# A change to a kernel

A Trainium2 kernel in raw Bass. Each change is traced through the code before it is run; then its result is given, and at the end why.

## The inputs

From the reference program:

~~~python
kernel_name = 'mk_xattn_ffn_d4_seqx_r8_09b288'
~~~

The reference program's inputs, by name, type and shape:

~~~text
x: float32 [4, 256, 256]
ctx_1024: float32 [4, 512, 128]
mask_BxS2_bf1: bool [4, 512]
L0_xattn_Wq: float32 [256, 256]
L0_xattn_bq: float32 [256]
L0_xattn_Wk: float32 [128, 256]
L0_xattn_bk: float32 [256]
L0_xattn_Wv: float32 [128, 256]
L0_xattn_bv: float32 [256]
L0_xattn_Wkv_dca: float32 [128, 512]
L0_xattn_bkv_dca: float32 [512]
L0_xattn_qn_w: float32 [16]
L0_xattn_qn_b: float32 [16]
L0_xattn_kn_w: float32 [16]
L0_xattn_kn_b: float32 [16]
L0_xattn_kn_dca_w: float32 [16]
L0_xattn_kn_dca_b: float32 [16]
L0_xattn_Wo: float32 [256, 256]
L0_xattn_bo: float32 [256]
L0_ffn_w_gate: float32 [256, 1024]
L0_ffn_w_up: float32 [256, 1024]
L0_ffn_w_down: float32 [1024, 256]
L1_xattn_Wq: float32 [256, 2048]
L1_xattn_Wk: float32 [128, 2048]
L1_xattn_Wv: float32 [128, 2048]
L1_xattn_Wo: float32 [2048, 256]
L1_xattn_gq: float32 [128]
L1_xattn_gk: float32 [128]
L1_ffn_in_gamma: float32 [256]
L1_ffn_in_beta: float32 [256]
L1_ffn_agg_w: float32 [256, 256]
L1_ffn_agg_b: float32 [256]
L1_ffn_pn_gamma: float32 [256]
L1_ffn_pn_beta: float32 [256]
L1_ffn_d1_w: float32 [256, 1024]
L1_ffn_d1_b: float32 [1024]
L1_ffn_d2_w: float32 [1024, 256]
L1_ffn_d2_b: float32 [256]
L1_ffn_bc_w: float32 [256, 256]
L1_ffn_bc_b: float32 [256]
L1_ffn_gate_w: float32 [256, 256]
L1_ffn_gate_b: float32 [256]
L1_ffn_out_gamma: float32 [256]
L1_ffn_out_beta: float32 [256]
L2_xattn_Wq: float32 [256, 2048]
L2_xattn_Wk: float32 [128, 1024]
L2_xattn_Wv: float32 [128, 1024]
L2_xattn_Wo: float32 [2048, 256]
L2_ffn_gate_w: float32 [64, 256]
L2_ffn_experts_w1: float32 [64, 176, 256]
L2_ffn_experts_w2: float32 [64, 256, 176]
L2_ffn_shared_gate_up: float32 [704, 256]
L2_ffn_shared_down: float32 [256, 352]
L3_xattn_Wq: float32 [256, 2048]
L3_xattn_Wk: float32 [128, 1024]
L3_xattn_Wv: float32 [128, 1024]
L3_xattn_Wo: float32 [2048, 256]
L3_ffn_gate_w: float32 [256, 32]
L3_ffn_w_gate: float32 [32, 256, 96]
L3_ffn_w_up: float32 [32, 256, 96]
L3_ffn_w_down: float32 [32, 96, 256]
~~~

## The kernel

This version passes the check below. Parts that the changes do not touch are left out, as marked.

~~~python
from contextlib import ExitStack
import concourse.bass as bass
from concourse import mybir
from concourse.alu_op_type import AluOpType as ALU
ACT = mybir.ActivationFunctionType
AX_X = mybir.AxisListType.X
F32 = mybir.dt.float32
F32R = mybir.dt.float32r
BF16 = mybir.dt.bfloat16
U8 = mybir.dt.uint8
P = 128
BATCH = 4
TOKENS = 1024
TT = TOKENS // P
D = 256
DC = D // P
KEYS = 512
KT = KEYS // P
CW = 128
HEADS = 16
# ... lines 21 to 26 left out
def wait_for(engine, semaphore, count):
    if not isinstance(count, int) or count > 0:
        engine.wait_ge(semaphore, count)
class Stage:
# ... lines 31 to 38 left out
    def sbuf(self, name, shape, dtype=F32):
        return self.stack.enter_context(self.nc.sbuf_tensor(f"{self.name}_{name}", shape, dtype))
# ... lines 41 to 44 left out
    def sem(self, name):
        self.semaphores.append(self.nc.alloc_semaphore(name=f"{self.name}_{name}"))
        return self.semaphores[-1]
    def sems(self, *names):
        return [self.sem(n) for n in names]
    def block(self):
# ... lines 51 to 70 stand in the diff
        self.m, self.dram = m, dram
        self.ctx = st.sbuf("ctx", [P, BATCH * KT, CW])
        self.ctx_t = st.sbuf("ctx_t", [CW, BATCH * KEYS])
        self.loaded, self.high_done = st.sems("ctx_loaded", "ctx_high_done")
    def sync(self, sp):
        sp.dma_start(self.ctx[:], self.dram["ctx"].rearrange("(t p) c -> p t c", p=P)).then_inc(self.loaded, 16)
        sp.dma_start(self.ctx_t[:], self.dram["ctx_t"]).then_inc(self.loaded, 16)
    def piece(self, n):
        m, half = self.m, self.PIECES // 2
        at = slice(n % half * BANK, (n % half + 1) * BANK)
# ... lines 81 to 83 left out
    def keep_high(self, act, n):
        of, high, _ = self.piece(n)
        act.wait_ge(self.loaded, 32)
        act.copy(high, of).then_inc(self.high_done, 1)
    def keep_low(self, dve, n):
        of, high, low = self.piece(n)
        dve.wait_ge(self.high_done, n + 1)
        dve.tensor_tensor(low, of, high.bitcast(F32), ALU.subtract)
class Norm:
    EPS = 1e-5
    SETS = 2
    def __init__(self, st, m, banks, whole=False, parts=False, keep=False):
        self.m, self.banks, self.whole, self.parts, self.keep = m, banks, whole, parts, keep
# ... lines 97 to 102 left out
        (self.stats_done, self.moments_done, self.spread_done, self.rstd_done, self.xn_done, self.turned, self.high_done,
         self.low_done) = st.sems("norm_stats_done", "norm_moments_done", "norm_spread_done", "norm_rstd_done",
                                  "norm_xn_done", "norm_turned", "norm_high_done", "norm_low_done")
        self.kept = self.low_done if parts else self.high_done
    def ready(self, engine):
        engine.wait_ge(self.kept, TT)
# ... lines 109 to 146 left out
    def gpsimd(self, pool):
        for n in range(self.SETS):
            at = slice(self.set_of(n)[0], self.set_of(n)[-1] + 1)
            pool.wait_ge(self.spread_done, n + 1)
            pool.tensor_tensor(self.rstd[:, at], self.spread[:, at], self.m.minus_half[:, at], ALU.pow).then_inc(self.rstd_done, 1)
    def tensor(self, pe, use=None):
        def use_tile(t):
            if use and t >= 0:
                pe.wait_ge(self.high_done, t + 1)
                use(t)
        for t in range(TT):
            pe.wait_ge(self.xn_done, t + 1)
            wait_for(pe, self.kept, t - 1)
            for c in range(DC):
                last = pe.transpose(self.banks[t % 2][:, c * P:(c + 1) * P], self.xn[:, t % self.slots, c * P:(c + 1) * P],
                                    self.m.ident[:])
            last.then_inc(self.turned, 1)
            use_tile(t - 1)
        use_tile(TT - 1)
    def scalar(self, act, after=None):
# ... lines 167 to 174 left out
def rms_stage(nc, m, dram, name, weights):
    sets = HEADS * P // BANK
    per_set = HEADS // sets
    key_tiles = BATCH * KT
# ... lines 179 to 182 left out
    with Stage(nc, m, name) as st:
        wk = st.sbuf("wk", [CW, HEADS * P])
        wq = st.sbuf("wq", [P, DC, HEADS * P])
# ... lines 186 to 197 left out
        turn_bank = st.banks("turn", 2)
        unit_bank = st.banks("unit", 4)
        norm = Norm(st, m, turn_bank, parts=True)
# ... lines 201 to 203 left out
        def set_of(n, k, q):
            kind, g, _ = units[ends[n]]
            count = per_set * (key_tiles if kind == "k" else TT)
            return (k if kind == "k" else q)[:, g * count:(g + 1) * count]
        def sums_of(unit):
            kind, g, t = unit
# ... lines 210 to 212 left out
            def _(sp):
                sp.dma_start(wk[:], dram["wk_all"]).then_inc(k_loaded, 16)
                weights.sync_first(sp)
                for n in range(2):
                    sp.wait_ge(row_kept, n + 1)
                    sp.dma_start(dram["rms"].rearrange("h t p -> (h t) p")[n * P:(n + 1) * P], rms_row[:, n, :]).then_inc(stored, 16)
                sp.wait_ge(stored, 32)
# ... lines 220 to 272 left out
            def _(dve):
                norm.vector(dve)
                def invert(n):
                    dve.wait_ge(root_done, n + 1)
                    dve.reciprocal(set_of(n, k_rms, m.q_rms), set_of(n, k_root, q_root)).then_inc(rms_done, 1)
                for n, unit in enumerate(units):
                    dve.wait_ge(squared, n + 1)
                    dve.tensor_reduce(sums_of(unit), squares[:, n % 4, :].rearrange("p (h d) -> p h d", h=per_set), AX_X,
                                      ALU.add).then_inc(added, 1)
                    if n - 4 in ends:
                        invert(ends.index(n - 4))
                invert(len(ends) - 1)
            @block.gpsimd
            def _(pool):
                pool.memset(eps_columns[:, 0:1], RMS_EPS).then_inc(cleared, 1)
                pool.memset(eps_columns[:, 1:2], RMS_EPS * P).then_inc(cleared, 1)
                norm.gpsimd(pool)
                pool.wait_ge(high_done, 1)
                pool.tensor_tensor(wk_low[:], wk[:], wk_high[:].bitcast(F32), ALU.subtract).then_inc(low_done, 1)
                pool.wait_ge(high_done, 2)
                pool.tensor_tensor(wq_low[:], wq[:], wq_high[:].bitcast(F32), ALU.subtract).then_inc(low_done, 1)
class HeadWeights:
    def __init__(self, st, dram, qk_norm):
        self.dram, self.qk_norm = dram, qk_norm
        self.wq = st.sbuf("wq", [P, 2, D])
# ... lines 298 to 300 left out
        self.loaded = st.sems("w_loaded0", "w_loaded1")
# ... lines 302 to 304 left out
    def load(self, sp, h, g, slot):
        for to, of, n in ((self.wq, "wq", h), (self.wk, "wk", g), (self.wv_t, "wv_t", g), (self.wo, "wo", h)):
# ... lines 307 to 313 left out
class Products:
# ... lines 315 to 318 left out
        self.loaded, self.product_made, self.product_kept = st.sems("p_loaded", "p_product_made", "p_product_kept")
    def sync(self, sp):
        for to, of in self.given:
            sp.dma_start(to[:], of.rearrange("h p n -> p h n")).then_inc(self.loaded, 16)
    def tensor(self, pe, h):
        wq, wk, wv_t, wo = [to for to, _ in self.given]
        if h == 0:
            pe.wait_ge(self.loaded, 16 * len(self.given))
        wait_for(pe, self.product_kept, h + 1 - len(self.banks))
        bank = self.banks[h % len(self.banks)]
        for c in range(DC):
            pe.matmul(bank[:, c * P:(c + 1) * P], wq[:, h, c * P:(c + 1) * P], wk[:, h // 2, :], start=True, stop=True)
        pe.matmul(bank[:, D:2 * D], wv_t[:, h // 2, :], wo[:, h, :], start=True, stop=True).then_inc(self.product_made, 1)
# ... lines 332 to 334 left out
def heads_stage(nc, m, dram, name, qk_norm, made=False):
# ... lines 336 to 343 left out
    with Stage(nc, m, name) as st:
# ... lines 345 to 382 left out
        turn_bank = st.banks("turn", 2)
# ... lines 384 to 396 left out
        set_up, gained, q_scale_done, first_high, a_done = st.sems("set_up", "gained", "q_scale_done", "first_high", "a_done")
# ... lines 398 to 444 left out
        with st.block() as block:
# ... lines 446 to 550 left out
            def _(act):
                def prepare(piece, head):
                    h, turn, slot = head
                    high, _, whole = parts_of[piece]
# ... lines 555 to 595 left out
            def _(dve):
                def prepare(piece, head):
                    h, turn, slot = head
                    if is_head(h, 0):
                        high, low, _ = parts_of[piece]
# ... lines 601 to 614 left out
                def step(pair, k, head, after):
# ... lines 616 to 650 left out
                    if exists(pair, 3):
                        dve.wait_ge(o_high_done, pair - 2)
                        held, of = (k - 3) % 2, (k - 3) % BATCH
                        high = o_high[:, held, :].bitcast(F32)
# ... lines 655 to 674 left out
            def _(pool):
# ... lines 676 to 683 left out
                def prepare(piece, head):
                    h, turn, slot = head
                    if not is_head(h, 0):
                        if made and piece == "a":
                            own, done, count = own_a, a_done, h
                        else:
                            own, done, count = own_high, split_done, parted(h, piece) - n_split
                        high, low, whole = parts_of[piece]
# ... lines 692 to 704 left out
                        pool.tensor_copy(high[at], of).then_inc(own, 1)
                        pool.wait_ge(own, count)
                        if piece not in on_bank:
                            pool.tensor_tensor(second_woken[:], m.ones[:, 0:1], m.ones[:, 0:1], ALU.mult)
                        pool.tensor_tensor(low[at], of, high[at].bitcast(F32), ALU.subtract).then_inc(done, 1)
# ... lines 710 to 716 left out
                if qk_norm:
                    pool.wait_ge(set_up, 1)
# ... lines 719 to 723 left out
H0 = 16
GROUP = 2
GROUPS = HEADS // GROUP
V0 = 32
SHARES = 4
# ... lines 729 to 738 stand in the diff
        wkv_last = st.sbuf("wkv_last", [CW, 2 * D])
        bq = st.sbuf("bq", [P, D])
        bkv = st.sbuf("bkv", [P, 2, 2 * D])
        sums = st.sbuf("sums", [P, 2 * HEADS])
        gain = st.sbuf("gain", [P, 5, H0])
        offset = st.sbuf("offset", [P, 5, H0])
        ctx_t = st.sbuf("ctx_t", [CW, BATCH * KEYS])
        ctx_common = st.sbuf("ctx_common", [CW, BATCH, P])
        ctx_last = st.sbuf("ctx_last", [CW, BATCH, P])
        head = st.sbuf("head", [P, 4, rows, H0])
        squares = st.sbuf("squares", [P, 2, rows, H0])
        variance = st.sbuf("variance", [P, 2, rows])
        root = st.sbuf("root", [P, 2, rows])
        rstd = st.sbuf("rstd", [P, 2, rows])
        eps_column = st.sbuf("eps_column", [P, 1])
# ... lines 754 to 781 stand in the diff
                    sp.dma_start(to[0:common, 4, :], dram[k].partition_broadcast(common)).then_inc(loaded, 16)
# ... lines 783 to 811 stand in the diff
                    if s < steps:
                        act.wait_ge(head_done, s + 1)
                        wait_for(act, variance_done, s - 1)
                        act.activation(squares[:, s % 2, :, :], head[:, s % 4, :, :], ACT.Square).then_inc(squares_done, 1)
                    if s >= 3:
                        split(s - 3)
                    if s < steps:
                        act.wait_ge(variance_done, s + 1)
                        wait_for(act, rstd_done, s - 1)
                        act.activation(root[:, s % 2, :], variance[:, s % 2, :], ACT.Sqrt, bias=eps_column[:],
                                       scale=1.0 / H0).then_inc(root_done, 1)
                    if s >= 4:
                        keep(s - 4)
# ... lines 825 to 848 stand in the diff
                    pool.wait_ge(scaled, s + 1)
                    pool.tensor_tensor(rows_of, rows_of, of_tiles(gain), ALU.mult).then_inc(gained, 1)
                    pool.wait_ge(gained, s + 1)
# ... lines 852 to 892 stand in the diff
            @block.vector
            def _(dve):
                links = 0
                def link(instruction):
                    nonlocal links
# ... lines 898 to 903 stand in the diff
                dve.wait_ge(cleared, 5)
# ... lines 905 to 918 stand in the diff
                                      ALU.mult).then_inc(own, 1)
                links += 2
                dve.wait_ge(own, links)
                dve.memset(sums[:], 0.0).then_inc(centred_done, 1)
                def biased(s):
# ... lines 924 to 941 stand in the diff
                            if n < KT - 1:
                                last = dve.tensor_tensor(m.v0[:, n, of_batch, 0:H0], of, bias, ALU.add)
                                continue
                            for to, kind, part in ((m.v0[:, n, of_batch, 0:H0], is_common, 0),
                                                   (m.v0_last[:, of_batch, 0:H0], is_last, 1)):
                                last = dve.scalar_tensor_tensor(to, of, kind[:], bkv_kept[:, part, :].rearrange(
                                    "p (h d) -> p h d", h=HEADS), ALU.mult, ALU.add)
                        last.then_inc(v_done, 1)
                def added(s):
                    dve.wait_ge(squares_done, s + 1)
                    wait_for(dve, root_done, s - 1)
                    dve.tensor_reduce(variance[:, s % 2, :], squares[:, s % 2, :, :], AX_X, ALU.add).then_inc(variance_done, 1)
                def scale(s):
                    dve.wait_ge(root_done, s + 1)
                    dve.reciprocal(rstd[:, s % 2, :], root[:, s % 2, :]).then_inc(rstd_done, 1)
                    dve.wait_ge(rstd_done, s + 1)
                    h = head[:, s % 4, :, :]
                    dve.tensor_tensor(h, h, per_row(rstd[:, s % 2, :]), ALU.mult).then_inc(scaled, 1)
# ... lines 960 to 968 stand in the diff
                        wait_for(dve, low_done, s - 3)
                        biased(s)
                    if s < steps:
                        added(s)
                    if 1 <= s <= steps:
# ... lines 974 to 979 stand in the diff
    slots = 8
    width = SHARES * H0
    sixteens = KEYS // LAST_KEYS
    with Stage(nc, m, "l0a") as st:
        coarse = st.sbuf("coarse", [P, 2, GROUP, 2, sixteens])
        top = st.sbuf("top", [P, 2, GROUP, 2])
        shift = st.sbuf("shift", [P, 2, 2, P], F32R)
        prob_t = st.sbuf("prob_t", [P, slots, KT, 2 * P])
        o_parts = st.sbuf("o_parts", [P, 2, 2, 2 * P])
        inverse = st.sbuf("inverse", [P, 2, 4, 4])
        scaled = st.sbuf("scaled", [P, 2, 4, 4 * H0])
# ... lines 991 to 995 left out
        (cleared, scores_ready, coarse_done, top_done, shift_high, shift_set, shift_turned, q_shifted, turned_ready, exp_done,
         pv_ready, o_kept, o_turned, inverse_done, o_scaled, added) = st.sems(
# ... lines 998 to 1006 left out
        steps = range(groups + 6)
        with st.block() as block:
            @block.sync
            def _(sp):
                output.load(sp)
                m.issue_repack(sp)
            @block.tensor
            def _(pe):
# ... lines 1015 to 1019 left out
                def turned_scores(g, u):
# ... lines 1021 to 1024 left out
                    for key in range(2):
                        first = (2 * half + key) * P
# ... lines 1027 to 1073 left out
            def _(act):
                for i in steps:
                    g = i - 2
                    for u in range(4):
                        if is_group(g):
                            j, half = u % 2, u // 2
                            if u == 0:
                                wait_for(act, pv_ready, g // 2 - 1)
                            act.wait_ge(turned_ready, 4 * g + u + 1)
                            act.activation(prob_t[:, (2 * g + j) % slots, 2 * half:2 * half + 2, :],
                                           turned_bank[u % 2][:].rearrange("p (n t) -> p n t", n=2), ACT.Exp,
                                           scale=scale).then_inc(exp_done, 1)
                        quad = quad_at(i, 4)
                        if u == 2 and quad is not None:
                            act.wait_ge(pv_ready, quad + 1)
                            wait_for(act, o_turned, quad - 1)
                            act.copy(o_parts[:, quad % 2, :, :], o_bank[:].rearrange("p (n t) -> p n t", n=2)
                                     ).then_inc(o_kept, 1)
# ... lines 1092 to 1154 left out
class OutputWeights:
    def __init__(self, st, m, dram):
        self.dram = dram
# ... lines 1158 to 1160 left out
    def load(self, sp):
        for quad in range(HEADS // 4):
            for h in range(4):
                first = (quad % 2 * 4 + h) * H0
# ... lines 1165 to 1167 left out
def small_output_stage(st, m, output):
    turn_bank = st.banks("turn", 4)
    y_bank = st.banks("y", 4)
    o_t = st.sbuf("o_t", [P, 4, DC, P])
    turned, kept, y_ready, x_added, biased = st.sems("turned", "kept", "y_ready", "x_added", "biased")
# ... lines 1173 to 1194 left out
        def _(act):
            for t in range(TT):
                act.wait_ge(turned, t + 1)
                wait_for(act, y_ready, t - 3)
                act.copy(o_t[:, t % 4, :, :], turn_bank[t % 4][:, 0:D].rearrange("p (c q) -> p c q", c=DC)).then_inc(kept, 1)
        @block.gpsimd
        def _(pool):
            pool.wait_ge(output.bo_loaded, 16)
            for t in range(TT):
                pool.tensor_tensor(m.x[:, t, :], m.x[:, t, :], output.bo[:], ALU.add).then_inc(biased, 1)
        @block.vector
        def _(dve):
            for t in range(TT):
                dve.wait_ge(biased, t + 1)
                dve.wait_ge(y_ready, t + 1)
                dve.tensor_tensor(m.x[:, t, :], m.x[:, t, :], y_bank[t % 4][:, 0:D], ALU.add).then_inc(x_added, 1)
# ... lines 1211 to 1215 left out
        st = stack.enter_context(Stage(nc, m, "l0o"))
# ... lines 1217 to 1243 left out
        kept = st.sbuf("kept", [P, 2, members, fours])
# ... lines 1245 to 1248 left out
        turn_bank = st.banks("turn", 2)
        y_bank = st.banks("y", 2)
        norm = Norm(st, m, turn_bank, parts=True)
# ... lines 1252 to 1266 left out
            def _(sp):
                sp.dma_start(wg[:], dram["w_gate"].rearrange("(c p) n -> p c n", p=P)).then_inc(gate_loaded, 16)
                sp.dma_start(wu[:], dram["w_up"].rearrange("(c p) n -> p c n", p=P)).then_inc(up_loaded, 16)
                rows_of = dram["w_down"].rearrange("(n p e) d -> e p n d", p=P, e=members)
                for e in range(members):
                    sp.dma_start(wd[:, 2 * e:2 * e + 2, :], rows_of[e]).then_inc(down_loaded, 16)
                context.sync(sp)
            @block.gpsimd
            def _(pool):
                norm.gpsimd(pool)
# ... lines 1277 to 1409 left out
def thought_stage(nc, m, dram, of_heads):
    eps = 1e-6
    chunks = HIDDEN1 // P
    B = BATCH
# ... lines 1414 to 1431 left out
        pick = st.sbuf("pick", [B, B, P])
# ... lines 1433 to 1445 left out
        parts = st.sbuf("parts", [P, D])
# ... lines 1447 to 1454 left out
        turn_bank, = st.banks("turn", 1)
# ... lines 1456 to 1462 left out
        norm = Norm(st, m, gate_bank, whole=True, keep=True)
# ... lines 1464 to 1499 left out
            def _(pool):
                pool.memset(rows_t[:], 0.0).then_inc(cleared, 1)
                pool.tensor_copy(to_group[:], m.ident[0:chunks, 0:chunks].rearrange("c (g i a) -> c i g a", g=groups, a=1).broadcast_to(
                    [chunks, span // P, groups, ROWS])).then_inc(cleared, 1)
                norm.gpsimd(pool)
                for n in range(2 + STEPS1):
                    pool.wait_ge(spread_done, n + 1)
                    pool.tensor_tensor(rstd[:], spread[:], m.minus_half[0:B, 0:1], ALU.pow).then_inc(rstd_done, 1)
                pool.wait_ge(said_kept, 2)
                for t in range(TT):
                    pool.wait_ge(gate_done, t + 1)
                    pool.tensor_tensor(gate[:, t, :], gate[:, t, :], said[:, t * B // TT, :], ALU.mult).then_inc(gated, 1)
                for n in range(2):
                    pool.wait_ge(out_spread_done, n + 1)
                    pool.tensor_tensor(out_rstd[:, half(n)], out_spread[:, half(n)], m.minus_half[:, half(n)],
                                       ALU.pow).then_inc(out_rstd_done, 1)
# ... lines 1516 to 1523 left out
                def project(w):
                    for c in range(DC):
                        last = pe.matmul(row_bank[0:B, 0:D], rows_t[:, c, 0:B], w[:, c, :], start=(c == 0), stop=(c == DC - 1))
                    last.then_inc(product_ready, 1)
# ... lines 1528 to 1614 left out
                def link(instruction):
                    nonlocal links
                    links += 1
                    instruction.then_inc(own, 1)
                    dve.wait_ge(own, links)
# ... lines 1620 to 1689 left out
        before = st.sbuf("before", [P, 2, P], BF16)
# ... lines 1691 to 1698 left out
        mask = st.sbuf("mask", [P, TT, experts])
# ... lines 1700 to 1703 left out
        turn_bank = st.banks("turn", 2)
        norm = Norm(st, m, turn_bank, whole=True, parts=True)
        shares = st.sbuf("shares", [experts, TOKENS])
        loaded, logits_ready, own, shifted, exp_done, masked, places_ready, shares_done, turned = st.sems(
            "loaded", "logits_ready", "own", "shifted", "exp_done", "masked", "places_ready", "shares_done", "turned")
# ... lines 1709 to 1714 left out
            def _(sp):
                sp.dma_start(gate_w[:], dram["gate_w"].rearrange("(c p) n -> p c n", p=P)).then_inc(loaded, 16)
                sp.dma_start(before_raw[:], dram["before"]).then_inc(loaded, 16)
                weights.sync_first(sp)
                sp.wait_ge(shares_copied, 2)
                sp.dma_start(dram["shares"][0:experts, :], shares[:]).then_inc(shares_stored, 16)
                sp.wait_ge(shares_stored, 16)
# ... lines 1722 to 1745 left out
            def _(act):
                norm.scalar(act)
                act.wait_ge(shifted, 1)
                act.activation(prob[:, :, 0:experts], logit[:], ACT.Exp).then_inc(exp_done, 1)
                weights.scalar_first(act)
            @block.gpsimd
            def _(pool):
                norm.gpsimd(pool)
                weights.gpsimd_first(pool)
# ... lines 1755 to 1758 left out
                def link(instruction):
                    nonlocal links
                    links += 1
                    instruction.then_inc(own, 1)
                    dve.wait_ge(own, links)
# ... lines 1764 to 1802 left out
class Grouped:
    EXPERTS, WIDTH, CHOSEN, SHARED = 64, 176, 6, 3
# ... lines 1805 to 1807 left out
    W_SLOTS, X_SLOTS, Y_SLOTS = 6, 6, 6
# ... lines 1809 to 1812 left out
def repack_grouped(nc, m, dram):
# ... lines 1814 to 1816 left out
    m.w_rows = nc.dram_tensor("w_rows", (of.EXPERTS, P, of.ROW), F32, kind="Internal").ap()
    m.repacked = nc.alloc_semaphore(name="repacked")
    to = m.w_rows[:, :, 0:DC * of.WIDTH].rearrange("(g e) p (c u) -> e c g p u", e=period, c=DC)
# ... lines 1820 to 1830 left out
        for e, first, tile, at, count in pieces:
# ... lines 1832 to 1846 left out
        for first in firsts:
# ... lines 1848 to 1862 left out
        before = st.sbuf("before", [P, 2, P], BF16)
# ... lines 1864 to 1871 left out
        mask = st.sbuf("mask", [P, TT, experts])
# ... lines 1873 to 1882 left out
        sums = st.sbuf("sums", [P, 2, experts // 2 + experts])
# ... lines 1884 to 1908 left out
        x_t = st.sbuf("x_t", [P, 2, D])
# ... lines 1910 to 1912 left out
        turn_bank = st.banks("turn", 2)
# ... lines 1914 to 1917 left out
        norm = Norm(st, m, turn_bank, whole=True, keep=True)
# ... lines 1919 to 1926 left out
        w_loaded = [st.sem(f"w_loaded{n}") for n in range(of.W_SLOTS)]
        x_loaded = [st.sem(f"x_loaded{n}") for n in range(of.X_SLOTS)]
# ... lines 1929 to 2133 left out
                def link(instruction):
                    nonlocal links
                    links += 1
                    instruction.then_inc(own, 1)
                    dve.wait_ge(own, links)
# ... lines 2139 to 2271 left out
class ExpertWeights:
    SLOTS = 4
# ... lines 2274 to 2276 left out
        self.dram, self.gated, self.shared, self.width = dram, gated, shared, width
        self.raw = st.sbuf("raw", [P, self.SLOTS, width])
        self.high = st.sbuf("high", [P, self.SLOTS, width], F32R)
        self.low = st.sbuf("low", [P, self.SLOTS, width], F32R)
        self.loaded = [st.sem(f"w_loaded{n}") for n in range(self.SLOTS)]
        self.high_done, self.low_done = st.sems("w_high_done", "w_low_done")
    def used(self, is_shared):
        return self.width if self.gated or is_shared else 2 * D
    def load(self, sp, j, slot, is_shared):
# ... lines 2286 to 2290 left out
    def keep_high(self, act, slot, turn, is_shared):
        n = self.used(is_shared)
        before = sum(1 for j in range(self.shared) if j % self.SLOTS == slot)
# ... lines 2294 to 2303 left out
        at = slice(0, self.used(is_shared))
# ... lines 2305 to 2315 left out
def mixture(nc, m, dram, name, experts, width, chosen, capacity, tiles, gated, shared, out=None):
# ... lines 2317 to 2319 left out
        experts_stage(st, m, dram["shares"], weights, width, tiles, gated, shared, out)
def experts_stage(st, m, shares, weights, width, tiles, gated, shared, out):
    halves = TOKENS // BANK
    slots = weights.SLOTS
    high, low = weights.high, weights.low
# ... lines 2325 to 2336 left out
     y_ready, act_kept, dve_kept, turned, x_added, stored) = st.sems(
# ... lines 2338 to 2359 left out
    with st.block() as block:
# ... lines 2361 to 2386 left out
        def _(pe):
# ... lines 2388 to 2394 left out
            def step(j, slot, turn, is_shared):
                first, final = isinstance(j, int) and j == 1, isinstance(j, int) and j == n_tiles
# ... lines 2397 to 2460 left out
        def _(pool):
            def step(j, slot, turn, is_shared):
                if exists(j, 0) and not (isinstance(j, int) and j < weights.FIRST):
                    weights.keep_low(pool, j, slot, is_shared)
            walk(pool, step)
# ... lines 2466 to 2499 left out
class Memory:
    def __init__(self, nc, stack):
        def sbuf(name, shape, dtype=F32):
            return stack.enter_context(nc.sbuf_tensor(name, shape, dtype))
        self.nc = nc
        self.banks = [stack.enter_context(nc.psum_tensor(f"bank{n}", [P, BANK], F32)) for n in range(8)]
        self.used_semaphores = []
        self.x = sbuf("x", [P, TT, D])
        self.ident = sbuf("ident", [P, P])
        self.ones = sbuf("ones", [P, 2])
        self.minus_half = sbuf("minus_half", [P, HEADS])
    def sbuf(self, stack, name, shape, dtype=F32):
        return stack.enter_context(self.nc.sbuf_tensor(name, shape, dtype))
# ... lines 2513 to 2517 left out
    def tokens(self, stack, name, whole, parts, keep, rms):
# ... lines 2519 to 2525 left out
        if rms:
            self.q_rms = self.sbuf(stack, name + "_q_rms", [P, HEADS * TT])
    def small_heads(self, stack):
        self.q0_t = self.sbuf(stack, "q0_t", [P, BATCH * GROUPS, 2 * P], F32R)
        self.k0_t = self.sbuf(stack, "k0_t", [P, BATCH * GROUPS, KEYS], F32R)
        self.v0 = self.sbuf(stack, "v0", [P, KT, BATCH * HEADS, H0 + 1])
        self.v0_last = self.sbuf(stack, "v0_last", [P, BATCH * HEADS, H0 + 1])
    def small_out(self, stack):
        self.o0 = self.sbuf(stack, "o0", [P, TT, D])
CAPACITY3 = 2 * (TOKENS * 8 // 32)
# ... lines 2536 to 2546 stand in the diff
                for stage, *arguments in stages:
                    stage(nc, m, *arguments)
        m.issue_repack = repack_grouped(nc, m, of("l2f_"))
        m.issue_fill = fill_slots(nc, m, dram["x"])
        normed("l0n", (small_attention, of("l0a_")), parts=False)
        m.context(stack)
        normed("l0g", (sparse_ffn_stage, of("l0f_")), whole=False)
        normed("l1n", (heads_stage, of("l1a_"), "l1a", True), whole=False, rms=True)
# ... lines 2555 to 2561 left out
def layouts(i):
# ... lines 2563 to 2573 left out
    ctx = i["ctx_1024"].reshape(BATCH * KEYS, CW)
# ... lines 2575 to 2615 left out
def kernel(**inputs):
# ... lines 2617 to 2621 left out
    dram = {n: nc.dram_tensor(f"in_{n}", v.shape, mybir.dt.from_np(v.dtype), kind="ExternalInput").ap() for n, v in arrays.items()}
    dram["rms"] = nc.dram_tensor("rms", (HEADS, BATCH * KT, P), F32, kind="Internal").ap()
# ... lines 2624 to 2627 left out
~~~

## The check

Each version is built for the chip and then run in the instruction-level simulator with its race detector on. The run must end, and the outputs must be finite and agree with the reference within bounds. A version can fail by a data race, a semaphore race, a deadlock, NaN or inf, wrong values, a read of memory that it has not written, or a refusal by the build. The simulator fills memory that was never written with NaN and refuses most reads of bytes that still belong to an earlier tile.

## Change 1, to the kernel above

~~~diff
--- before.py
+++ after.py
@@ -51,20 +51,6 @@
         if self.m.used_semaphores:
             self.nc.clear_and_free_semaphores(self.m.used_semaphores)
         return self.nc.Block()
-def load_stage(nc, m, dram):
-    with Stage(nc, m, "load") as st:
-        loaded, set_up = st.sems("loaded", "set_up")
-        with st.block() as block:
-            @block.sync
-            def _(sp):
-                sp.dma_start(m.x[:], dram["x"].rearrange("(t p) d -> p t d", p=P)).then_inc(loaded, 16)
-                sp.dma_start(m.ident[:], dram["ident"]).then_inc(loaded, 16)
-                sp.wait_ge(loaded, 32)
-            @block.gpsimd
-            def _(pool):
-                pool.memset(m.minus_half[:], -0.5).then_inc(set_up, 1)
-                pool.memset(m.ones[:], 1.0).then_inc(set_up, 1)
-                pool.wait_ge(set_up, 2)
 class Context:
     PIECES = 2 * BATCH * KEYS // BANK
     def __init__(self, st, m, dram):
@@ -729,10 +715,12 @@
 LAST_KEYS = 16
 def small_project_stage(nc, m, dram):
     steps = (TT + BATCH * KT) // 2
-    query_steps = TT // 2
+    key_steps = BATCH * KT // 2
+    key_tiles = BATCH * KT
+    shared_from = steps - 3
     eps = 1e-6
     rows = 2 * HEADS
-    common, w_loads, gain_loads = P - LAST_KEYS, 7, 12
+    common, kv_loads, q_loads, gain_loads = P - LAST_KEYS, 5, 2, 12
     with Stage(nc, m, "l0p") as st:
         wq = st.sbuf("wq", [P, DC, D])
         wkv = st.sbuf("wkv", [CW, 2 * D])
@@ -754,28 +742,37 @@
         parts = st.sbuf("parts", [P, 2, rows, SHARES, H0], F32R)
         is_last = st.sbuf("is_last", [P, 1])
         is_common = st.sbuf("is_common", [P, 1])
-        minus = st.sbuf("minus", [P, 2, H0])
+        minus = st.sbuf("minus", [P, 3, H0])
         bkv_kept = st.sbuf("bkv_kept", [P, 2, D])
         project_bank = st.banks("project", 4)
         turn_bank = st.banks("turn", 4)
         norm = Norm(st, m, turn_bank[0:2], whole=True)
-        (w_loaded, loaded, ctx_loaded, own, centred_done, cleared, shares_set, projected, head_done, v_done, squares_done,
-         variance_done, root_done, rstd_done, scaled, gained, normed, high_done, low_done, turned, kept, kinds_set) = st.sems(
-            "w_loaded", "loaded", "ctx_loaded", "own", "centred_done", "cleared", "shares_set", "projected", "head_done",
+        (x_loaded, set_up, kv_loaded, q_loaded, loaded, ctx_loaded, own, centred_done, cleared, shares_set, projected, head_done, v_done, squares_done,
+         variance_done, root_done, rstd_done, scaled, gained, normed, high_done, low_done, turned, kept, shared_kept, kinds_set) = st.sems(
+            "x_loaded", "set_up", "kv_loaded", "q_loaded", "loaded", "ctx_loaded", "own", "centred_done", "cleared", "shares_set", "projected", "head_done",
             "v_done", "squares_done", "variance_done", "root_done", "rstd_done", "scaled", "gained", "normed",
-            "high_done", "low_done", "turned", "kept", "kinds_set")
+            "high_done", "low_done", "turned", "kept", "shared_kept", "kinds_set")
+        def kept_place(s, n):
+            to, per_batch, at = (m.k0_t, KT, 2 * s + n // 2) if s < key_steps else (m.q0_t, TT // BATCH, 2 * s + n // 2 - key_tiles)
+            b, tile = divmod(at, per_batch)
+            first = b * GROUPS + n % 2 * (GROUPS // 2)
+            return to[:, first:first + GROUPS // 2, tile * P:(tile + 1) * P]
+        def turned_group(n):
+            return turn_bank[n][:].rearrange("p (g q) -> p g q", g=GROUPS // 2)
+        def act_keeps(s):
+            return 4 if s < shared_from else 2
         def per_row(a):
             return a.rearrange("p (h a) -> p h a", a=1).broadcast_to([P, a.shape[-1], H0])
         with st.block() as block:
             @block.sync
             def _(sp):
-                sp.dma_start(wq[:], dram["wq"].rearrange("(c p) n -> p c n", p=P)).then_inc(w_loaded, 16)
-                sp.dma_start(wkv[:], dram["wkv"]).then_inc(w_loaded, 16)
-                sp.dma_start(wkv_last[:], dram["wkv_last"]).then_inc(w_loaded, 16)
-                sp.dma_start(bq[:], dram["bq"].partition_broadcast(P)).then_inc(w_loaded, 16)
-                sp.dma_start(bkv[:, 0, :], dram["bkv"].partition_broadcast(P)).then_inc(w_loaded, 16)
-                sp.dma_start(bkv[0:common, 1, :], dram["bkv"].partition_broadcast(common)).then_inc(w_loaded, 16)
-                sp.dma_start(bkv[common:P, 1, :], dram["bkv_last"].partition_broadcast(LAST_KEYS)).then_inc(w_loaded, 16)
+                sp.dma_start(wkv[:], dram["wkv"]).then_inc(kv_loaded, 16)
+                sp.dma_start(wkv_last[:], dram["wkv_last"]).then_inc(kv_loaded, 16)
+                sp.dma_start(bkv[:, 0, :], dram["bkv"].partition_broadcast(P)).then_inc(kv_loaded, 16)
+                sp.dma_start(bkv[0:common, 1, :], dram["bkv"].partition_broadcast(common)).then_inc(kv_loaded, 16)
+                sp.dma_start(bkv[common:P, 1, :], dram["bkv_last"].partition_broadcast(LAST_KEYS)).then_inc(kv_loaded, 16)
+                sp.dma_start(wq[:], dram["wq"].rearrange("(c p) n -> p c n", p=P)).then_inc(q_loaded, 16)
+                sp.dma_start(bq[:], dram["bq"].partition_broadcast(P)).then_inc(q_loaded, 16)
                 for to, q, k, last in ((gain, "qn_w", "kn_w", "kn_dca_w"), (offset, "qn_b", "kn_b", "kn_dca_b")):
                     for n, w in enumerate((q, q, k, k)):
                         sp.dma_start(to[:, n, :], dram[w].partition_broadcast(P)).then_inc(loaded, 16)
@@ -783,29 +780,24 @@
                     sp.dma_start(to[common:P, 4, :], dram[last].partition_broadcast(LAST_KEYS)).then_inc(loaded, 16)
             @block.scalar
             def _(act):
+                act.dma_start(m.x[:], dram["x"].rearrange("(t p) d -> p t d", p=P)).then_inc(x_loaded, 16)
                 act.dma_start(ctx_t[:], dram["ctx_t"]).then_inc(ctx_loaded, 16)
+                act.dma_start(m.ident[:], dram["ident"]).then_inc(x_loaded, 16)
                 norm.scalar(act)
                 def split(s):
-                    high = parts[:, s % 2, :, 0:2, :] if s < query_steps else parts[:, s % 2, :, 0:4:2, :]
+                    high = parts[:, s % 2, :, 0:4:2, :] if s < key_steps else parts[:, s % 2, :, 0:2, :]
                     act.wait_ge(normed, s + 1)
                     wait_for(act, turned, s - 1)
-                    if s in (query_steps, query_steps + 1):
+                    if s % key_steps < 2:
                         for j in range(2):
-                            kind = minus[:, int(s % 2 and j), :].rearrange("p (h d) -> p h d", h=1)
+                            kind = minus[:, int(s % 2 and j) if s < key_steps else 2, :].rearrange("p (h d) -> p h d", h=1)
                             act.copy(parts[:, s % 2, j * HEADS:(j + 1) * HEADS, 3, :], kind.broadcast_to([P, HEADS, H0]))
                     act.copy(high, head[:, s % 4, :, :].rearrange("p h (a d) -> p h a d", a=1).broadcast_to(
                         [P, rows, 2, H0])).then_inc(high_done, 1)
                 def keep(s):
-                    act.wait_ge(turned, s + 1)
-                    for j in range(2):
-                        to, per_batch, at = ((m.q0_t, TT // BATCH, 2 * s + j) if s < query_steps else
-                                             (m.k0_t, KT, 2 * s + j - TT))
-                        b, n = divmod(at, per_batch)
-                        for half in range(2):
-                            first = b * GROUPS + half * (GROUPS // 2)
-                            last = act.copy(to[:, first:first + GROUPS // 2, n * P:(n + 1) * P],
-                                            turn_bank[2 * j + half][:].rearrange("p (g q) -> p g q", g=GROUPS // 2))
-                    last.then_inc(kept, 1)
+                    for n in range(act_keeps(s)):
+                        act.wait_ge(turned, 4 * s + n + 1)
+                        act.copy(kept_place(s, n), turned_group(n)).then_inc(kept, 1)
                 act.wait_ge(cleared, 5)
                 act.wait_ge(kinds_set, 3)
                 for s in range(steps + 3):
@@ -825,24 +817,27 @@
                 keep(steps - 1)
             @block.gpsimd
             def _(pool):
+                pool.memset(m.minus_half[:], -0.5).then_inc(set_up, 1)
+                pool.memset(m.ones[:], 1.0).then_inc(set_up, 1)
                 pool.memset(eps_column[:], eps).then_inc(cleared, 1)
                 pool.memset(ctx_common[:], 0.0).then_inc(cleared, 1)
                 pool.memset(ctx_last[:], 0.0).then_inc(cleared, 1)
                 pool.memset(minus[:], 0.0).then_inc(cleared, 1)
                 pool.memset(parts[:, :, :, 3, :].bitcast(F32), 0.0).then_inc(cleared, 1)
-                norm.gpsimd(pool)
                 pool.wait_ge(cleared, 5)
                 pool.wait_ge(ctx_loaded, 16)
                 last_tiles = ctx_t[:].rearrange("c (b n q) -> c b n q", b=BATCH, n=KT)[:, :, KT - 1, :]
                 pool.tensor_copy(ctx_common[:, :, 0:common], last_tiles[:, :, 0:common]).then_inc(shares_set, 1)
                 pool.tensor_copy(ctx_last[:, :, common:P], last_tiles[:, :, common:P]).then_inc(shares_set, 1)
+                pool.wait_ge(set_up, 2)
+                norm.gpsimd(pool)
                 pool.memset(m.v0[:, 0:KT - 1, :, H0], 1.0)
                 pool.wait_ge(kinds_set, 3)
                 for to, kind in ((m.v0[:, KT - 1, :, H0], is_common), (m.v0_last[:, :, H0], is_last)):
                     pool.tensor_copy(to, kind[:].broadcast_to([P, BATCH * HEADS]))
                 pool.wait_ge(loaded, 16 * gain_loads)
                 for s in range(steps):
-                    kind = 0 if s < query_steps else 2 + s % 2
+                    kind = 2 + s % 2 if s < key_steps else 0
                     rows_of = head[:, s % 4, :, :].rearrange("p (t h) d -> p t h d", t=2)
                     def of_tiles(a):
                         return a[:, kind:kind + 2, :].rearrange("p t (a d) -> p t a d", a=1).broadcast_to([P, 2, HEADS, H0])
@@ -852,41 +847,50 @@
                     pool.tensor_tensor(rows_of, rows_of, of_tiles(offset), ALU.add).then_inc(normed, 1)
             @block.tensor
             def _(pe):
-                norm.tensor(pe)
-                norm.ready(pe)
-                pe.wait_ge(centred_done, 1)
-                pe.wait_ge(shares_set, 2)
                 def project(s):
                     wait_for(pe, head_done, s - 1)
-                    if s - 2 >= query_steps:
-                        pe.wait_ge(v_done, s - 1 - query_steps)
+                    if 2 <= s < key_steps + 2:
+                        pe.wait_ge(v_done, s - 1)
+                    if s == key_steps:
+                        pe.wait_ge(centred_done, 2)
                     for j in range(2):
                         i, bank = 2 * s + j, project_bank[s % 2 * 2 + j]
-                        if i < TT:
+                        if i >= key_tiles:
                             for c in range(DC):
-                                last = pe.matmul(bank[:, 0:D], m.x_t[:, c, i * P:(i + 1) * P], wq[:, c, :],
+                                last = pe.matmul(bank[:, 0:D], m.x_t[:, c, (i - key_tiles) * P:(i - key_tiles + 1) * P], wq[:, c, :],
                                                  start=(c == 0), stop=(c == DC - 1))
-                        elif (i - TT) % KT == KT - 1:
-                            b = (i - TT) // KT
-                            pe.matmul(bank[:], ctx_common[:, b, :], wkv[:], start=True, stop=False)
-                            last = pe.matmul(bank[:], ctx_last[:, b, :], wkv_last[:], start=False, stop=True)
+                        elif i % KT == KT - 1:
+                            if i == KT - 1:
+                                pe.wait_ge(shares_set, 2)
+                            pe.matmul(bank[:], ctx_common[:, i // KT, :], wkv[:], start=True, stop=False)
+                            last = pe.matmul(bank[:], ctx_last[:, i // KT, :], wkv_last[:], start=False, stop=True)
                         else:
-                            last = pe.matmul(bank[:], ctx_t[:, (i - TT) * P:(i - TT + 1) * P], wkv[:], start=True, stop=True)
+                            last = pe.matmul(bank[:], ctx_t[:, i * P:(i + 1) * P], wkv[:], start=True, stop=True)
                     last.then_inc(projected, 1)
                 def turn(s):
                     pe.wait_ge(low_done, s + 1)
-                    wait_for(pe, kept, s)
                     heads = 2 * GROUPS // 4 * GROUP
                     for n in range(4):
+                        if s:
+                            if n < act_keeps(s - 1):
+                                pe.wait_ge(kept, sum(act_keeps(u) for u in range(s - 1)) + n + 1)
+                            else:
+                                pe.wait_ge(shared_kept, 2 * (s - 1 - shared_from) + n - 1)
                         for g in range(GROUPS // 2):
                             first = n * heads + g * GROUP
                             last = pe.transpose(turn_bank[n][:, g * P:(g + 1) * P],
                                                 parts[:, s % 2, first:first + GROUP, :, :].bitcast(F32).rearrange(
                                                     "p h a d -> p (h a d)"), m.ident[:])
-                    last.then_inc(turned, 1)
+                        last.then_inc(turned, 1)
+                pe.wait_ge(ctx_loaded, 16)
+                pe.wait_ge(centred_done, 1)
                 project(0)
+                project(1)
+                pe.wait_ge(x_loaded, 32)
+                norm.tensor(pe)
+                norm.ready(pe)
                 for s in range(steps + 3):
-                    if s + 1 < steps:
+                    if 1 <= s and s + 1 < steps:
                         project(s + 1)
                     if s >= 3:
                         turn(s - 3)
@@ -898,6 +902,16 @@
                     links += 1
                     instruction.then_inc(own, 1)
                     dve.wait_ge(own, links)
+                def centre(w):
+                    n = w.shape[1]
+                    link(dve.tensor_reduce(sums[:, 0:n], w, AX_X, ALU.add))
+                    link(dve.scalar_tensor_tensor(w, per_row(sums[:, 0:n]), -1.0 / H0, w, ALU.mult, ALU.add))
+                dve.wait_ge(kv_loaded, 16 * kv_loads)
+                for w in (wkv[:], wkv_last[:], bkv[:, 0, :], bkv[:, 1, :]):
+                    centre(w.rearrange("p (h a d) -> p h a d", h=HEADS, a=2)[:, :, 0, :])
+                dve.memset(sums[:], 0.0).then_inc(centred_done, 1)
+                dve.wait_ge(centred_done, 1)
+                dve.wait_ge(x_loaded, 32)
                 norm.vector(dve)
                 link(dve.tensor_reduce(is_last[:], m.ident[:, common:P], AX_X, ALU.add))
                 link(dve.tensor_scalar(is_common[:], is_last[:], -1.0, 1.0, ALU.mult, ALU.add))
@@ -905,14 +919,9 @@
                 dve.memset(minus[:, 0, 0:2], -1.0).then_inc(kinds_set, 1)
                 for at, kind in ((slice(0, 2), is_common), (slice(2, 4), is_last)):
                     dve.tensor_scalar(minus[:, 1, at], kind[:].broadcast_to([P, 2]), -1.0, None, ALU.mult).then_inc(kinds_set, 1)
-                dve.wait_ge(w_loaded, 16 * w_loads)
-                for w in [wq[:].rearrange("p c (h d) -> p (c h) d", d=H0), bq[:].rearrange("p (h d) -> p h d", d=H0)] + [
-                        w.rearrange("p (h a d) -> p h a d", h=HEADS, a=2)[:, :, 0, :]
-                        for w in (wkv[:], wkv_last[:], bkv[:, 0, :], bkv[:, 1, :])]:
-                    n = w.shape[1]
-                    link(dve.tensor_reduce(sums[:, 0:n], w, AX_X, ALU.add))
-                    last = dve.scalar_tensor_tensor(w, per_row(sums[:, 0:n]), -1.0 / H0, w, ALU.mult, ALU.add)
-                    link(last)
+                dve.wait_ge(q_loaded, 16 * q_loads)
+                centre(wq[:].rearrange("p c (h d) -> p (c h) d", d=H0))
+                centre(bq[:].rearrange("p (h d) -> p h d", d=H0))
                 for n, kind in enumerate((is_common, is_last)):
                     dve.tensor_scalar(bkv_kept[:, n, :].rearrange("p (h d) -> p h d", h=HEADS),
                                       bkv[:, 1, :].rearrange("p (h a d) -> p h a d", h=HEADS, a=2)[:, :, 1, :], kind[:], None,
@@ -924,18 +933,18 @@
                     for j in range(2):
                         i, bank = 2 * s + j, project_bank[s % 2 * 2 + j]
                         to = head[:, s % 4, j * HEADS:(j + 1) * HEADS, :]
-                        if i < TT:
+                        if i >= key_tiles:
                             last = dve.tensor_tensor(to, bank[:, 0:D].rearrange("p (h d) -> p h d", h=HEADS),
                                                      bq[:].rearrange("p (h d) -> p h d", h=HEADS), ALU.add)
                         else:
                             kinds = [a.rearrange("p (h a d) -> p h a d", h=HEADS, a=2)
-                                     for a in (bank[:], bkv[:, int((i - TT) % KT == KT - 1), :])]
+                                     for a in (bank[:], bkv[:, int(i % KT == KT - 1), :])]
                             last = dve.tensor_tensor(to, kinds[0][:, :, 0, :], kinds[1][:, :, 0, :], ALU.add)
                     last.then_inc(head_done, 1)
-                    if s >= query_steps:
+                    if s < key_steps:
                         for j in range(2):
                             i, bank = 2 * s + j, project_bank[s % 2 * 2 + j]
-                            b, n = divmod(i - TT, KT)
+                            b, n = divmod(i, KT)
                             of_batch = slice(b * HEADS, (b + 1) * HEADS)
                             of, bias = (a.rearrange("p (h a d) -> p h a d", h=HEADS, a=2)[:, :, 1, :]
                                         for a in (bank[:], bkv[:, 0, :]))
@@ -960,9 +969,13 @@
                 def split(s):
                     dve.wait_ge(high_done, s + 1)
                     of = parts[:, s % 2, :, :, :]
-                    low = 2 if s < query_steps else 1
+                    low = 1 if s < key_steps else 2
                     dve.tensor_tensor(of[:, :, low, :], head[:, s % 4, :, :], of[:, :, 0, :].bitcast(F32),
                                       ALU.subtract).then_inc(low_done, 1)
+                def keep(s):
+                    for n in range(act_keeps(s), 4):
+                        dve.wait_ge(turned, 4 * s + n + 1)
+                        dve.tensor_copy(kept_place(s, n), turned_group(n)).then_inc(shared_kept, 1)
                 for s in range(steps + 3):
                     if s < steps:
                         dve.wait_ge(projected, s + 1)
@@ -974,6 +987,9 @@
                         scale(s - 1)
                     if s >= 3:
                         split(s - 3)
+                    if s >= 4:
+                        keep(s - 4)
+                keep(steps - 1)
 def small_attention_stage(nc, m, output):
     scale = float(H0) ** -0.5
     groups, quads = BATCH * GROUPS, BATCH * GROUPS // 2
@@ -2536,11 +2552,10 @@
 def build(nc, dram):
     def of(prefix):
         return {k[len(prefix):]: v for k, v in dram.items() if k.startswith(prefix)} | {
-            k: dram[k] for k in ("mask", "rms", "before", "pick", "ctx", "ctx_t")} | {"shares": shares}
+            k: dram[k] for k in ("x", "ident", "mask", "rms", "before", "pick", "ctx", "ctx_t")} | {"shares": shares}
     shares = nc.dram_tensor("shares", (64, TOKENS), F32, kind="Internal").ap()
     with ExitStack() as stack:
         m = Memory(nc, stack)
-        load_stage(nc, m, dram)
         def normed(name, *stages, whole=True, parts=True, keep=False, rms=False):
             with ExitStack() as tokens:
                 m.tokens(tokens, name, whole, parts, keep, rms)
~~~

### Trace

1. Hunks in order.
 - `load_stage` and its call are removed. It filled `m.x`, `m.ident`, `m.minus_half` and `m.ones`, and waited `loaded` 32 and `set_up` 2.
 - Constants: `key_steps`, `key_tiles`, `shared_from`. Load counts are split into `kv_loads` 5 and `q_loads` 2.
 - `minus` grows to three rows. New semaphores are `x_loaded`, `set_up`, `kv_loaded`, `q_loaded`, `shared_kept`. Helpers: `kept_place`, `turned_group`, `act_keeps`.
 - SP loads are reordered. Act issues x, ctx_t and ident.
 - Act: `split` uses key-first share layouts; `keep` works bank by bank, two or four banks.
 - Pool: memsets of `minus_half` and `ones`; `norm.gpsimd` moves later; `kind` is flipped.
 - PE: two projections run before the norm; `turned` is raised once per bank; the waits on `kept` and `shared_kept` are new.
 - DVE: `centre` runs in two parts; `biased` and `split` are flipped; a new `keep` writes `k0_t`/`q0_t`.
 - `of` adds "x" and "ident".

2. Numbers. TT = 8, KT = 4, BATCH*KT = 16, so steps = 12, key_steps = 8, key_tiles = 16 and shared_from = 9. The key steps are s = 0..7 and the query steps s = 8..11. `act_keeps` is 4 for s = 0..8 and 2 for s = 9, 10, 11. `heads` = 2*8//4*2 = 8 rows per turn bank, so bank n reads rows 8n..8n+7 of `parts[:, s % 2]`.

3. Who fills what `load_stage` filled? x and ident each give 16 on `x_loaded`. PE waits 32 before `norm.tensor`, and DVE waits 32 before `norm.vector`. Pool waits `set_up` 2 before `norm.gpsimd`, which reads `minus_half`. Act's `norm.scalar` body is left out; no read of `m.x` by it can be shown from the printed lines. The DMA page of the Trainium skill says only the full count means the data has landed; 32 from two DMAs is the full total, so the printed consumers are covered.

4. Centring. DVE waits `kv_loaded` 80. `centre` on wkv, wkv_last and both bkv rows is linked after each instruction, so every write is complete before the memset that raises `centred_done` to 1. DVE then waits for that memset before later reuse of `sums`. The second part does wq with n = 32, which is exactly the width of `sums` (2*16), then bq with n = 16. A second memset gives `centred_done` 2. `project(8)` waits 2 under `if s == key_steps`, which covers wq. These reads are ordered.

5. Does starting early deadlock? PE needs `ctx_loaded` 16 and `centred_done` 1. `project(1)` handles tile 3 and waits `shares_set` 2. Pool raises that after `cleared` 5 and `ctx_loaded`, before it enters the norm. DVE's first centring waits only on DMAs. No cycle arises there. `project(0)` and `project(1)` use project banks 0..3, and the norm uses turn banks 0 and 1.

6. Reuse of project banks. `project(2)` waits `head_done` 1 and `v_done` 1, so step 0 has been read by both. `project(9)` waits `head_done` 8 and `v_done` 8; steps 0..7 give exactly 8. `project(10)` waits `head_done` 9, which covers query step 8. All three agree.

7. Shares. For keys, high goes to slots 0 and 2, low to slot 1, minus to slot 3. For queries, high goes to 0 and 1, low to 2, zero to 3. `s % key_steps < 2` is true for s = 0, 1, 8, 9, so each parity buffer gets the key kind and later the zero row `minus[:, 2]`. Pool's `kind` at s = 1 is 3, covering tiles 2 and 3 with gain rows 3 and 4. The indices are correct.

8. Turn bank reuse. `turn(1)` bank n waits `kept` n+1. `turn(9)` waits `kept` 32+n+1, all four from act, as act_keeps(8) = 4. `turn(10)`: banks 0 and 1 wait `kept` 37 and 38; banks 2 and 3 wait `shared_kept` 1 and 2. `turn(11)`: `kept` 39 and 40, `shared_kept` 3 and 4. DVE's `keep(9)` in trip 13 gives the first two, after its own `split(10)`, so PE is not held by its own result. No bank collision or deadlock is found here. DVE reads PSUM and writes SBUF, which is legal.

9. The unit of `turned` changed: `last.then_inc(turned, 1)` now sits inside `for n in range(4)`, giving four per step. `keep` was rescaled to `4 * s + n + 1`. Act's `split`, however, still has `wait_for(act, turned, s - 1)`. `split(s)` overwrites `parts[:, s % 2]`, which `turn(s - 2)` reads. Complete reading of that buffer needs `turned` >= 4*(s - 1). Does another wait cover the gap?

10. Early trip: `split(2)` runs in act's trip 5 and its own wait is only `turned` 1. In trip 4 act ran `keep(0)`, which waited up to `turned` 4. All of `turn(0)` is then finished, so this trip is covered by program order on act. Middle trip: `split(8)` in trip 11 follows `keep(6)`, which waited 28 = 4*7. `split(10)` in trip 13 follows `keep(8)` in trip 12, with act_keeps(8) = 4, so it waited 36 = 4*9. Covered too.

11. Last trip: `split(11)` runs in trip 14 and writes `parts[:, 1, :, 0:2, :]`, all 32 rows. The reader is `turn(9)`, which needs 40. Act's preceding `keep(9)` in trip 13 has act_keeps(9) = 2 and waits 37 and 38 only. `split(11)`'s own wait is `turned` 10. So banks 2 and 3 of `turn(9)`, reading rows 16..31, may still be running.

12. Can `normed` 12 supply the missing order? Pool's step 11 follows `scaled` 12, raised by DVE's `scale(11)` in trip 12. In that trip `scale(11)` precedes `split(9)`, which raises `low_done` 10, the very value `turn(9)` waits for. So `normed` 12 does not depend on `turn(9)`. DVE waits 39 and 40 in `keep(9)` of trip 13, but nothing it raises afterwards is awaited by act before `split(11)`: in trip 14 act goes straight to it, since s = 14 is not below steps. DVE's own `split(11)` write is ordered, by that `keep(9)`; act's is not.

13. Could PE be certain to finish first? PE goes on to bank 2 after raising 38, while act copies bank 1 and then starts the split. That is likely to separate them in time, and the values may well come out right, but no semaphore orders the pair. The overview page of the Trainium skill says that the engines run in parallel and synchronize only through semaphores.

14. Weighing. Loads, centring, projection banks, shares and turn-bank counts trace clean. One fault remains: act's high copy of step 11 into `parts[:, 1]` against PE's transposes of step 9 from banks 2 and 3, ordered only up to `turned` 38 where 40 is needed. It does not depend on data, so a detector working by ordering should report it. Forecast: a data race on `parts` near the end of the projection stage; the chance of passing rests on the accesses being far apart in time.

Verdict before the run: it fails with a data race (chance of passing: 14 in 100).

### Result

The version failed with a data race.

~~~text
RaceCondition: Single-core race (core 0)
WRITE(l0p_parts) without proper synchronization with prior op READ(l0p_parts) which is PE instruction #205, but this WRITE is only synchronized with PE instructions through #204.
Prior Instruction I-648 :  PE Matmult wait:S[l0p_kept]>=35 out=[dt.float32@bank6_set:[[512, 128], [1, 128]]] in=[dt.float32@ident_set:[[128, 128], [1, 128]], dt.float32@l0p_parts_set+3072:[[4096, 128], [1, 128]]] start_tensor_calc=True stop_tensor_calc=True is_transpose=True tile_size=(128, 128) tile_position=(0, 0) 
Current Instruction I-279 : ACT TensorCopy wait:S[l0p_turned]>=10 out=[dt.float32r@l0p_parts_set+2048:[[4096, 128], [64, 32], [1, 32]]] in=[dt.float32@l0p_head_set+1536:[[2048, 128], [16, 32], [0, 2], [1, 16]]]  update:S[l0p_high_done]++1
~~~

## Trying a fix

Steps 9 and 11 found this fault. The ACT write with `turned` >= 10 is `split(11)`; PE #205 with `kept` >= 35 is `turn(9)`, bank 2; #204 closes bank 1. The repair makes `split` count four `turned` per step, like both `keep` functions.

~~~diff
--- before.py
+++ after.py
@@ -788,5 +788,5 @@
                     high = parts[:, s % 2, :, 0:4:2, :] if s < key_steps else parts[:, s % 2, :, 0:2, :]
                     act.wait_ge(normed, s + 1)
-                    wait_for(act, turned, s - 1)
+                    wait_for(act, turned, 4 * (s - 1))
                     if s % key_steps < 2:
                         for j in range(2):
~~~

`split(11)` now waits for `turned` 40, the last bank of `turn(9)`, and DVE's low write follows through `high_done`. The new risk is a deadlock, but `turn(9)` needs only `low_done` 10 and `kept` 36, both raised by trip 12, while `split(11)` runs in trip 14. For s below 2 no wait is made. What remains is a second fault in the left-out bodies, such as `norm.scalar`, or in a later stage. Chance of passing: 89 in 100.

The patched version passed the check.

The run confirms that `4 * (s - 1)` removes the reported race and that no second fault fails the check; the patched version was not run on a chip. It cures the fault: `split(11)` waits for the whole of `turn(9)`, and earlier steps were already held that far by `keep`. For one copy over all 32 rows it gives up only the unsafe overlap; a copy split by rows could start its first half at 38.

## Why change 1 failed

A wait on a reader's semaphore protects a buffer by itself only if its count reaches the last reader's increment, in the unit that the increments now have. In the starting kernel `turned` rose once per step, after the last transpose, so act's wait for `s - 1` covered the whole turn that read the buffer. The change raised `turned` four times per step and left that wait as it was. Act's four-bank `keep` hid the low count up to `split(10)`; from step 9 on, banks 2 and 3 went to DVE, and `split(11)` lost that cover.

The Trainium skill's overview says that engines synchronize only through semaphores, so a chip has the same unordered overwrite. Whether the accesses overlap there was not run.

The trace in hindsight. The forecast was right. Steps 9 to 12 decided it, and recounted, they hold; so do 37 to 40 on `kept` and 1 to 4 on `shared_kept` in step 8.

Step 1 is false in "the waits on `kept` and `shared_kept` are new": the old `turn` already had `wait_for(pe, kept, s)`; the change replaced it with per-bank waits. Its "a new `keep` writes `k0_t`/`q0_t`" is too wide as well: `act_keeps` is 4 through s = 8, so DVE's `keep` copies only at s = 9 to 11, where `kept_place` gives `q0_t`.

The result settles step 13's doubt: the checker reports the pair by missing order, whatever the timing. Step 3 left act's `norm.scalar` open, its body being left out; the patched version's pass settles that for the check. The trace named no second fault, and the pass shows none.

To carry over. When a semaphore's increment moves into an inner loop, recount every wait on it and rescale each one whose order no other wait gives; and when one engine's waiting work is shared out to another, check whether its dropped waits had been protecting a later overwrite.
